# A change to a kernel

A Trainium2 kernel in raw Bass. Each change is traced through the code before it is run; then its result is given, and at the end why.

## The inputs

The reference program's inputs, by name, type and shape:

~~~text
L0_attn_x: float32 [2, 1024, 128]
L0_attn_W_attn: float32 [128, 384]
L0_attn_b_attn: float32 [384]
L0_attn_W_proj: float32 [128, 128]
L0_attn_b_proj: float32 [128]
L0_ffn_weight: float32 [128, 128]
L0_ffn_ln_gamma: float32 [128]
L0_ffn_ln_beta: float32 [128]
L1_attn_Wq: float32 [1024, 128]
L1_attn_Wk: float32 [256, 128]
L1_attn_Wv: float32 [256, 128]
L1_attn_Wo: float32 [128, 1024]
L1_ffn_W_lin: float32 [128, 128]
L1_ffn_b_lin: float32 [128]
L1_ffn_gate_w: float32 [8, 128]
L1_ffn_left: float32 [8, 128, 4]
L1_ffn_right: float32 [8, 4, 128]
~~~

## The kernel

This version passes the check below. Parts that the changes do not touch are left out, as marked.

~~~python
from contextlib import ExitStack
import concourse.bass as bass
from concourse import mybir
F32 = mybir.dt.float32
BF16 = mybir.dt.bfloat16
F32R = mybir.dt.float32r
ALU = mybir.AluOpType
ACT = mybir.ActivationFunctionType
AX = mybir.AxisListType
RED = bass.bass_isa.ReduceOp
P = 128
B, T, C = 2, 1024, 128
NT = B * T // P
TPB = T // P
SPAN = 512
NSPAN = B * T // SPAN
TPS = SPAN // P
H0, D0 = 16, 8
GH = 4
NG = H0 // GH
GROUPS = [(b, g) for b in range(B) for g in range(NG)]
ALIBI_ROWS = 4
QK_ROWS = 9 * D0
MAX_K = 96
EXP_K = MAX_K + 3
VW = 16
STRIP = 32
H1, KV1, D1 = 16, 4, 64
HPG = H1 // KV1
QT = H1 * D1 // P
NCH = B * T // P
PROJ = 2 + QT
PROJ_OF = [range(0, 4), range(4, 8), range(8, PROJ), range(0)]
V_BY_ACT = 0
SIN_SLOTS, TURN_SLOTS = 3, 4
E1, R1, TOPK = 8, 4, 2
GL = E1 + E1 * R1
WCOLS = {}
# ... lines 39 to 45 left out
NW = _at
FRONT = WCOLS["q1"][0]
CCOLS = {}
# ... lines 49 to 53 left out
NC_ = _at
UNITS = [(0, [(0, 0, 512)]), (0, [(1, 1, 384), (3, 3, 128)]), (0, [(2, 2, 256)]),
         (1, [(0, 4, 512)]), (1, [(1, 4, 512)]), (1, [(2, 4, 512)]), (1, [(3, 4, 512)]),
         (1, [(4, 4, 512)]), (1, [(5, 5, 384), (7, 7, 128)]), (1, [(6, 6, 256)])]
NU = len(UNITS)
NSTEP = NU * len(GROUPS)
UNIT_W = [sum(n for _, _, n in segs) for _, segs in UNITS]
MAXU = [[(h, a, 0)] + ([(h, b_, a + 1)] if b_ is not None else [])
        for h in range(GH) for a, b_ in ((7, None), (6, 0), (5, 1), (4, 2))]
MAXU += [[(h, 3, 0), (h + 1, 3, 4)] for h in (0, 2)]
NMAX = len(MAXU)
EARLY = 5
P_SLOTS = 3
ST_BANKS = 3
OP_SLOTS = 3
FIRST_ITEMS = 24
ITEM_RATE = 2.5
LEAD = 16
TAIL_STEP = NSTEP - LEAD + 2
def item_stream():
    out = []
    for n in range(len(GROUPS)):
        for u in range(NMAX):
            out.append(("max", n, u))
            if u == 1 and n:
                out.append(("turn", n - 1, 0))
    out += [("xn2T", b, 0) for b in range(B)] + [("turn", len(GROUPS) - 1, 0)]
    return out, out + [("yt", 0, 0), ("yt", 0, 1), ("yt", 1, 0), ("yT", 0, 0), ("yt", 1, 1), ("proj", 0, 0),
                       ("yT", 1, 0), ("back", 0, 0), ("proj", 1, 0), ("back", 1, 0), ("xn1T", 0, 0)]
MAIN_ITEMS, ITEMS = item_stream()
TURN_AT = {n: k for k, (kind, n, _) in enumerate(ITEMS) if kind == "turn"}
ITEM_AT = {(kind, n): k for k, (kind, n, u) in enumerate(ITEMS) if u == 0}
TRI = []
for _s in range(NSTEP):
    TRI.append((TRI[-1] if TRI else 0) + sum(i0 == j for j, i0, _ in UNITS[_s % NU][1]))
TAIL = len(ITEMS) - len(MAIN_ITEMS)
LN1_STEP = TAIL_STEP + TAIL
def items_of_step(s):
    def upto(s):
        return min(len(MAIN_ITEMS), FIRST_ITEMS + int(ITEM_RATE * s), (s + LEAD) * len(MAIN_ITEMS) // NSTEP) \
            + (TAIL if s == NSTEP - 1 else min(TAIL - 1, max(0, s - TAIL_STEP)))
    return range(upto(s - 1) if s else 0, upto(s))
def step_of(k):
    return next(s for s in range(NSTEP) if k in items_of_step(s))
X2_STEP = NU
FFN_STEP = step_of(len(MAIN_ITEMS) - 1) + 1
def build(nc, x, w, wright, consts, alibi_q, alibi_k, masks, out):
    alibi_q, alibi_k, masks = (v.bitcast(BF16) for v in (alibi_q, alibi_k, masks))
    with ExitStack() as ctx:
        def sb(name, shape, dt=F32, c=ctx):
            return c.enter_context(nc.sbuf_tensor(name, shape, dt))
        def sem(name):
            return ctx.enter_context(nc.semaphore(name))
        PS = ctx.enter_context(nc.psum_tensor("PS", [P, 8, 512], F32))
# ... lines 108 to 111 left out
        W = {n: w_sb[:, a:b] for n, (a, b) in WCOLS.items()}
        K = {n: c_sb[:, a:b] for n, (a, b) in CCOLS.items()}
# ... lines 114 to 141 left out
        rden = sb("rden", [P, 2, TPS * GH], F32, l0)
# ... lines 143 to 145 left out
        l0.close()
        l1 = ExitStack()
        faded = xn[:, 0:QT, :]
        twT = xn[0:E1 * R1, TPB:NT, :].rearrange("p (s n) c -> p s (n c)", s=2)
        oT = sb("oT", [P, 2, QT, SPAN], F32, l1)
        fT = sb("fT", [P, SPAN], F32, l1)
        vdec = sb("vdec", [P, 2, KV1, HPG, D1], F32, l1)
        vk = sb("vk", [P, 2, 2 * KV1 * D1], F32, l1)
        sm = sb("sm", [P, 4, SPAN], F32, l1)
        by_sin = sb("by_sin", [P, SIN_SLOTS, SPAN], F32, l1)
        turned = sb("turned", [P, TURN_SLOTS, SPAN], F32, l1)
        qr = sb("qr", [P, 2, QT, SPAN], F32, l1)
        kr = sb("kr", [P, 2, 2, SPAN], F32, l1)
        q_hi = sb("q_hi", [P, 2, QT, P], F32R, l1)
        q_lo = sb("q_lo", [P, 2, QT, P], F32R, l1)
        k_hi = sb("k_hi", [P, 2, 2, 2, P], F32R, l1)
        k_lo = sb("k_lo", [P, 2, 2, 2, P], F32R, l1)
        qd = sb("qd", [P, 2, QT, P], F32, l1)
        state = sb("state", [P, 2, QT, P], F32, l1)
        l1.close()
        spare, taken = oT[:, 1, :, :].rearrange("p k t -> p (k t)"), [0]
        def of_spare(n, c):
            taken[0] += n * c
            return spare[:, taken[0] - n * c:taken[0]].rearrange("p (n c) -> p n c", n=n)
        gl_sb, ex = of_spare(NT, GL), of_spare(NT, E1)
        sc = of_spare(NT, 2 * E1)
        kept, top, col = of_spare(NT, 2 * E1), of_spare(NT, 8), of_spare(3, NT)
        tw = w_sb[:, WCOLS["attn"][0]:WCOLS["attn"][0] + NT * E1 * R1].rearrange("p (n c) -> p n c", n=NT)
        q_scr = nc.dram_tensor("q_scr", [B, H0, 3 * D0, T], BF16, kind="Internal").ap()
        k_scr = nc.dram_tensor("k_scr", [B, H0, 5 * D0, T], BF16, kind="Internal").ap()
        s_front = sem("s_front")
        s_masks = sem("s_masks")
        s_big = sem("s_big")
# ... lines 179 to 185 left out
        fillD, freeD = sem("fillD"), sem("freeD")
# ... lines 187 to 210 left out
        s_zero = sem("s_zero")
# ... lines 212 to 217 left out
        s_sc, s_sm = sem("s_sc"), sem("s_sm")
# ... lines 219 to 221 left out
        RA, RD = [], []
        FIRST = range(NSPAN // B)
        RA += [("xnT", i) for i in FIRST] + [(name, i) for i in FIRST for name in "qk"]
        RD += [("v", i) for i in FIRST]
        SECOND = range(NSPAN // B, NSPAN)
        UB = [("xnT", i) for i in SECOND] + [(name, i) for i in SECOND for name in "qk"] + [("v", i) for i in SECOND]
        UB_AT = {n: k for k, n in enumerate(UB)}
        def parts_of(k):
            if k < NSPAN:
                return part_a[:, k, :, :]
            t = SPAN * ((k - NSPAN) // 2)
            return part_b[:, k % 2, :, t:t + SPAN]
# ... lines 234 to 238 left out
        POST = []
# ... lines 240 to 244 left out
        PJ = [("p", 0, m) for m in range(PROJ)]
        GATE_CHUNK = 1
        Z = [("vk", 0)]
# ... lines 248 to 264 left out
        def sums(c):
            return c - c // TPB
        def later(c):
            return c - (c + TPB - 1) // TPB
        def fades(c):
            return c - (c + TPB - 1) // TPB - c // TPB
        def states(c):
            return 2 * sums(c)
        def bank_a(k):
            return (k % 4, 4) if k < A1 else (2 + k % 2, 2)
        def wait_rotated(engine, n):
            i, m = divmod(n, PROJ)
            engine.wait_ge(s_kr, 2 * i + min(m, 2))
            if QT * i + max(m - 2, 0):
                engine.wait_ge(s_qr, QT * i + max(m - 2, 0))
# ... lines 280 to 282 left out
        OP_EACH = 16 * (1 + 2 * GH)
        SCR_EACH = 16 * 8 * NSPAN // B
        @block.sync
        def _(sp):
# ... lines 287 to 292 left out
            def store(b, n, a, src, cs):
                for at in ((a,) if n == 0 or a == 2 else (a, a + 3)):
                    dst = (q_scr, k_scr)[n][b, :, D0 * at:D0 * at + D0, cs]
                    sp.dma_start(dst, src).then_inc(s_scr[b], 16)
# ... lines 297 to 312 left out
            def load_m(n):
                slot = n % OP_SLOTS
                sp.wait_ge(s_item_used, TURN_AT[n] + 1)
                for h in range(GH):
                    sp.dma_start(q_op[MAX_K:MAX_K + 3, slot, h, :],
                                 mrow[MAX_K + 3 * h:MAX_K + 3 * h + 3, n % 2, :]).then_inc(s_mop[n % 2], 16)
            def store_parts(ks):
                for k in ks:
                    i, n = divmod(k, 2)
                    b, half = divmod(i, 2)
                    for a in range(3):
                        sp.wait_ge(s_part[a], k + 1)
                        store(b, n, a, parts_of(k)[:, a, :], slice(SPAN * half, SPAN * half + SPAN))
            store_parts(range(NSPAN))
            sp.wait_ge(s_clear, 2)
            for r0, r1, k0 in ((0, ALIBI_ROWS, 0), (MAX_K, EXP_K, ALIBI_ROWS)):
                rows = alibi_k[k0:k0 + r1 - r0].rearrange("r (o t) -> r o t", o=1)
                sp.dma_start(k_op[r0:r1, :, :, :].rearrange("r s h t -> r (s h) t"),
                             rows.broadcast_to([r1 - r0, OP_SLOTS * GH, T])).then_inc(s_kconst, 16)
            for n in range(OP_SLOTS):
                load_ops(n)
# ... lines 334 to 344 left out
            def turn_halves(i, ms):
                if i == NSPAN:
                    return
                for m in ms:
                    n = PROJ * i + m
                    sp.wait_ge(s_pj_free, PJ_at[("p", i, m)] + 1)
                    if n >= TURN_SLOTS:
                        wait_rotated(sp, n - TURN_SLOTS + 1)
                    for odd in range(2):
                        sp.dma_start(turned[odd:P:2, n % TURN_SLOTS, :], by_sin[1 - odd:P:2, n % SIN_SLOTS, :]).then_inc(s_turned[n % TURN_SLOTS], 16)
            def store_out(i):
                sp.wait_ge(s_pj_free, PJ_at[("back", i)] + 1)
                sp.dma_start(ot[:, TPS * i:TPS * i + TPS, :], x_sb[:, TPS * i:TPS * i + TPS, :]).then_inc(s_out, 16)
# ... lines 358 to 366 left out
        def _(pe):
            mm, tr = nc.tensor.matmul, nc.tensor.transpose
            def unit_a(name):
                k = A_at[name]
                bank, banks = bank_a(k)
                if k >= banks:
                    pe.wait_ge(freeA, k - banks + 1)
                return PS[:, bank, :]
            def unit_d(name):
                k = D_at[name]
                if k >= 4:
                    pe.wait_ge(freeD, k - 3)
                return PS[:, 4 + k % 4, :]
# ... lines 380 to 386 left out
            for i in FIRST:
                pe.wait_ge(freeA, A_at[("xnT", i)] + 1)
                cs = slice(SPAN * i, SPAN * i + SPAN)
                for n, name in enumerate("qk"):
                    mm(unit_a((name, i)), W["attn"][:, C * n:C * n + C], xnT[:, cs], start=True, stop=True).then_inc(fillA, 1)
                ps = unit_d(("v", i))
                for j in range(TPS):
# ... lines 394 to 535 left out
            def turn_heads(i, g):
                b, half = divmod(i, 2)
                ps = unit_d(("yt", i, g))
                for j in range(TPS):
                    last = tr(ps[:, P * j:P * j + P],
                              yacc[:, NG * b + g, SPAN * half + P * j:SPAN * half + P * j + P], W["ident"])
                last.then_inc(fillD, 1)
            def outputs_turned(i):
                ps = unit_a(("yT", i))
                pe.wait_ge(freeD, D_at[("yt", i, NG - 1)] + 1)
                for j in range(TPS):
                    last = tr(ps[:, P * j:P * j + P], y[:, i % 2, j, :], W["ident"])
                last.then_inc(fillA, 1)
            def project(i):
                ps = unit_a(("proj", i))
                mm(ps, wq_c[:, :], xn2T[:, SPAN * i:SPAN * i + SPAN], start=True, stop=False)
                pe.wait_ge(freeA, A_at[("yT", i)] + 1)
                mm(ps, W["proj"], yT[:, i % 2, :], start=False, stop=True).then_inc(fillA, 1)
            def back(i):
                pe.wait_ge(freeA, A_at[("proj", i)] + 1)
                ps = unit_d(("back", i))
                for j in range(TPS):
                    last = tr(ps[:, P * j:P * j + P], sT[:, i % 2, P * j:P * j + P], W["ident"])
                last.then_inc(fillD, 1)
            def bank01(name):
                k = PJ_at[name]
                if k >= 2:
                    pe.wait_ge(s_pj_free, k - 1)
                return PS[:, k % 2, :]
            def bank7(name):
                k = Z_at[name]
                if k:
                    pe.wait_ge(s_zf, k)
                return PS[:, 7, :]
            def project1(i, ms):
                if i == NSPAN:
                    return
                for m in ms:
                    w = W["k1"][:, P * m:P * m + P] if m < 2 else W["q1"][:, P * (m - 2):P * (m - 2) + P]
                    mm(bank01(("p", i, m)), w, xnT[:, SPAN * i:SPAN * i + SPAN], start=True, stop=True).then_inc(s_pj, 1)
            def chunk_vk(c):
                if c == NCH:
                    return
                i, ch = divmod(c, TPS)
                ps = bank7(("vk", c))
                mm(ps[:, 0:KV1 * D1], xnT[:, P * c:P * c + P], W["v1"], start=True, stop=True)
                pe.wait_ge(s_kr, 2 * (i + 1))
                for pr in range(2):
                    last = tr(ps[:, KV1 * D1 + P * pr:KV1 * D1 + P * pr + P], kr[:, i % 2, pr, P * ch:P * ch + P], W["ident"])
                last.then_inc(s_z, 1)
            def score(c, g):
                i, ch = divmod(c, TPS)
                m = KV1 * c + g
                if m >= 2:
                    pe.wait_ge(s_sm, m - 1)
                if g % 2 == 0:
                    pe.wait_ge(s_hi, 4 * c + 3 + g // 2)
                    pe.wait_ge(s_lo, 4 * c + 3 + g // 2)
                out_ = PS[:, 2 + m % 2, :].rearrange("p (a t) -> p a t", a=HPG)
                tiles = slice(HPG * (g // 2), HPG * (g // 2) + HPG)
                for n, (k_part, q_part) in enumerate(((k_hi, q_hi), (k_hi, q_lo), (k_lo, q_hi))):
                    last = mm(out_, k_part[:, c % 2, g // 2, g % 2, :], q_part[:, c % 2, tiles, :], start=(n == 0), stop=(n == 2))
                last.then_inc(s_sc, 1)
            def mix(c, pr):
                first = c % TPB == 0
                if c:
                    pe.wait_ge(s_oT, 2 * c + pr - 1)
                pe.wait_ge(s_zf, Z_at[("vk", c)] + 1)
                for q in range(2):
                    g = 2 * pr + q
                    m = KV1 * c + g
                    pe.wait_ge(s_sm, m + 1)
                    last = mm(PS[D1 * q:D1 * q + D1, 4 + pr, :], vk[:, c % 2, D1 * g:D1 * g + D1], sm[:, m % 4, :],
                              start=True, stop=first, skip_group_check=True)
                if not first:
                    pe.wait_ge(s_qd, later(c + 1))
                    pe.wait_ge(s_state, states(c))
                    for a in range(HPG):
                        last = mm(PS[:, 4 + pr, P * a:P * a + P], state[:, c % 2, HPG * pr + a, :],
                                  qd[:, c % 2, HPG * pr + a, :], start=False, stop=True, skip_group_check=True)
                last.then_inc(s_o, 1)
            def kv_sums(c):
                if c % TPB == TPB - 1:
                    return
                pe.wait_ge(s_vd, (KV1 - V_BY_ACT) * (sums(c) + 1))
                pe.wait_ge(s_vd_a, HPG * V_BY_ACT * (sums(c) + 1))
                if c:
                    pe.wait_ge(s_state, states(c))
                for g in range(KV1):
                    pr, q = divmod(g, 2)
                    last = mm(PS[D1 * q:D1 * q + D1, 6, 256 * pr:256 * pr + 256],
                              vk[:, c % 2, KV1 * D1 + D1 * g:KV1 * D1 + D1 * g + D1],
                              vdec[:, c % 2, g, :, :].rearrange("p h e -> p (h e)"), start=True, stop=True,
                              skip_group_check=True)
                last.then_inc(s_kv, 1)
            def span_out(i):
                ps = bank7(("out", i))
                cs = slice(SPAN * i, SPAN * i + SPAN)
                mm(ps, W["lin1"], xnT[:, cs], start=True, stop=False)
                pe.wait_ge(s_zf, Z_at[("twT", i)] + 1)
                mm(ps, right_sb[:, :], twT[:, i % 2, :], start=False, stop=False)
                pe.wait_ge(s_oT, 2 * TPS * (i + 1))
                for kt in range(QT):
                    last = mm(ps, W["wo1"][:, C * kt:C * kt + C], oT[:, i % 2, kt, :], start=False, stop=(kt == QT - 1))
                last.then_inc(s_z, 1)
            def span_back(i):
                ps = bank01(("back", i))
                pe.wait_ge(s_zf, Z_at[("out", i)] + 1)
                for j in range(TPS):
                    last = tr(ps[:, P * j:P * j + P], fT[:, P * j:P * j + P], W["ident"])
                last.then_inc(s_pj, 1)
            def turn_late(i):
                ps = bank7(("xn1T", i))
                pe.wait_ge(s_xn, NT + TPS * (i + 1))
                for j in range(TPS):
                    last = tr(ps[:, P * j:P * j + P], xn[:, TPS * i + j, :], W["ident"])
                last.then_inc(s_z, 1)
            def gate(i):
                ps = bank01(("gl", i))
                if i in SECOND:
                    pe.wait_ge(s_zf, Z_at[("xn1T", i)] + 1)
                for j in range(TPS):
                    last = mm(ps[:, GL * j:GL * j + GL], xnT[:, SPAN * i + P * j:SPAN * i + P * j + P], W["gl1"],
                              start=True, stop=True)
                last.then_inc(s_pj, 1)
            def turn_weighted(i):
                ps = bank7(("twT", i))
                pe.wait_ge(s_tw, 1)
                for j in range(TPS):
                    last = tr(ps[0:E1 * R1, P * j:P * j + P], tw[:, TPS * i + j, :], W["ident"])
                last.then_inc(s_z, 1)
            pe.wait_ge(s_big, 48)
            for name in POST:
                if name[0] == "yt":
                    turn_heads(*name[1:])
                elif name[0] == "p":
                    project1(0, name[2:])
                else:
                    {"yT": outputs_turned, "proj": project, "back": back}[name[0]](name[1])
            pe.wait_ge(freeA, len(RA))
            pe.wait_ge(freeD, len(RD))
            pe.wait_ge(s_zero, 3)
            chunk_vk(0)
            for c in range(NCH):
                i, ch = divmod(c, TPS)
                f = PROJ_OF[ch]
                score(c, 0)
                if ch == 0 and i:
                    turn_weighted(i - 1)
                score(c, 1)
                if ch == 0 and i:
                    span_out(i - 1)
                if c == GATE_CHUNK:
                    turn_late(SECOND[0])
                project1(i + 1, f[0:1])
                score(c, 2)
                mix(c, 0)
                score(c, 3)
                if c == GATE_CHUNK:
                    turn_late(SECOND[1])
                project1(i + 1, f[1:3])
                mix(c, 1)
                kv_sums(c)
                project1(i + 1, f[3:])
                if ch == 1 and i:
                    span_back(i - 1)
                if c == GATE_CHUNK:
                    for j in range(NSPAN):
                        gate(j)
                chunk_vk(c + 1)
# ... lines 706 to 709 left out
        def _(v):
            n_dve = [0]
            vec = nc.vector
            def link(ins):
                n_dve[0] += 1
                ins.then_inc(dve, 1)
                v.wait_ge(dve, n_dve[0])
            def note(ins):
                n_dve[0] += 1
                return ins.then_inc(dve, 1)
            def settle():
                v.wait_ge(dve, n_dve[0])
            def moments(b, eps, load=False):
                tiles = range(TPB * b, TPB * b + TPB)
                for i in tiles:
                    if load and i % TPS == 0:
                        v.wait_ge(s_x[i // TPS], 16)
                    note(vec.bn_stats(out=stats[:, i, :], in_=x_sb[:, i, :]))
                settle()
                for i in tiles:
                    note(vec.bn_aggr(out=mv[:, i, :], in_=stats[:, i, :]))
                settle()
                t = slice(tiles[0], tiles[-1] + 1)
                vec.tensor_scalar(std[:, t], mv[:, t, 1], eps, None, ALU.add).then_inc(s_var, 1)
            def normalise(b, turn):
                v.wait_ge(s_std, turn + 1)
                t = slice(TPB * b, TPB * b + TPB)
                link(vec.reciprocal(rstd[:, t], rstd[:, t]))
                for i in range(TPB * b, TPB * b + TPB):
                    vec.tensor_scalar(xn[:, i, :], x_sb[:, i, :], mv[:, i, 0:1], rstd[:, i:i + 1],
                                      ALU.subtract, ALU.mult).then_inc(s_xn, 1)
            def wait_d(name):
                k = D_at[name]
                v.wait_ge(fillD, k + 1)
                return PS[:, 4 + k % 4, :]
            def left(k):
                v.wait_ge(s_part[0], k + 1)
                vec.tensor_tensor(rest[:, k, :], rest[:, k, :], part_a[:, k, 0, :], ALU.subtract).then_inc(s_left, 1)
            def third(k):
                v.wait_ge(s_part[1], k + 1)
                vec.tensor_tensor(part_a[:, k, 2, :], rest[:, k, :], part_a[:, k, 1, :], ALU.subtract).then_inc(s_part[2], 1)
            def bias_v(t0, ps):
                n = ps.shape[1]
                return vec.tensor_tensor(vaug[:, t0:t0 + n, :, 0:D0], ps.rearrange("p n (h d) -> p n h d", d=D0),
                                         W["bv"].rearrange("p (a h d) -> p a h d", a=1, d=D0).broadcast_to([P, n, H0, D0]),
                                         ALU.add)
# ... lines 756 to 775 left out
            def largest():
                v.wait_ge(s_item_used, len(MAIN_ITEMS))
                link(vec.tensor_reduce(small[:, 0:1], W["ffn0"], AX.X, ALU.add, apply_absolute_value=True))
                vec.tensor_reduce(small[:, 1:2], xn2T[:, :], AX.X, ALU.max, apply_absolute_value=True).then_inc(s_gmax, 1)
# ... lines 780 to 792 left out
            def quantise():
                top_q = 128.0 - 1e-5
                for h in range(B):
                    cs = slice(T * h, T * h + T)
                    link(vec.tensor_scalar(xn2T[:, cs], xn2T[:, cs], small[:, 5:6], top_q, ALU.mult, ALU.min))
                    vec.tensor_scalar(xn2T[:, cs], xn2T[:, cs], -top_q, None, ALU.max).then_inc(s_clip, 1)
# ... lines 799 to 847 left out
            def normalise_heads(i, g, ps):
                ps = ps.rearrange("p (m w) -> p m w", w=STRIP)
                link(vec.reciprocal(rden[:, g % 2, :], ps[:, :, D0]))
                return vec.tensor_tensor(y[:, i % 2, :, GH * D0 * g:GH * D0 * (g + 1)].rearrange("p n (h d) -> p n h d", d=D0),
                                         ps[:, :, 0:D0].rearrange("p (n h) d -> p n h d", h=GH),
                                         rden[:, g % 2, :].rearrange("p (n h a) -> p n h a", h=GH, a=1)
                                         .broadcast_to([P, TPS, GH, D0]), ALU.mult)
            def add_to_x(i, ps):
                xs = x_sb[:, TPS * i:TPS * i + TPS, :]
                return vec.tensor_tensor(xs, ps.rearrange("p (n c) -> p n c", n=TPS), xs, ALU.add)
            def acc(s):
                n, u = divmod(s, NU)
                if u in (2, 9):
                    v.wait_ge(s_pv, s + 1)
                    half = UNITS[u][0]
                    if u == 2 and n in (0, NSPAN - 1):
                        v.wait_ge(s_scr[n > 0], SCR_EACH)
                    vec.tensor_copy(yacc[:, n, SPAN * half:SPAN * half + SPAN], PS[:, 7, :]).then_inc(s_acc, 1)
# ... lines 866 to 883 left out
            def after_attention():
                v.wait_ge(s_big, 48)
                for name in POST:
                    if name[0] == "yt":
                        normalise_heads(*name[1:], wait_d(name)).then_inc(freeD, 1)
                        v.wait_ge(freeD, D_at[name] + 1)
                    elif name[0] == "back":
                        add_to_x(name[1], wait_d(name)).then_inc(freeD, 1)
                    elif name[0] == "p":
                        rope(0, name[2:])
                v.wait_ge(freeD, len(RD))
            wide = lambda a: a.rearrange("p (n o) -> p n o", o=1).broadcast_to([P, NT, E1])
            def gate_logits():
                for i in range(NSPAN):
                    k = PJ_at[("gl", i)]
                    v.wait_ge(s_pj, k + 1)
                    vec.tensor_copy(gl_sb[:, TPS * i:TPS * i + TPS, :],
                                    PS[:, k % 2, 0:TPS * GL].rearrange("p (n c) -> p n c", n=TPS)).then_inc(s_pj_free, 1)
                v.wait_ge(s_pj_free, PJ_at[("gl", NSPAN - 1)] + 1)
                link(vec.tensor_reduce(col[:, 0, :], gl_sb[:, :, 0:E1], AX.X, ALU.max))
                vec.tensor_tensor(ex[:, :, :], gl_sb[:, :, 0:E1], wide(col[:, 0, :]), ALU.subtract).then_inc(s_glx, 1)
            def gate_weights():
                v.wait_ge(s_ex, 1)
                link(vec.tensor_reduce(col[:, 1, :], ex[:, :, :], AX.X, ALU.add))
                link(vec.reciprocal(col[:, 2, :], col[:, 1, :]))
                link(vec.memset(sc[:, :, E1:], -1.0))
                link(vec.tensor_tensor(sc[:, :, 0:E1], ex[:, :, :], wide(col[:, 2, :]), ALU.mult))
                for i in range(NT):
                    note(vec.max(top[:, i, :], sc[:, i, :]))
                settle()
            def gate_products():
                link(vec.memset(top[:, :, TOPK:8], -1.0))
                for i in range(NT):
                    note(vec.match_replace(kept[:, i, :], top[:, i, :], sc[:, i, :], 0.0))
                settle()
                link(vec.tensor_tensor(kept[:, :, 0:E1], sc[:, :, 0:E1], kept[:, :, 0:E1], ALU.subtract))
                vec.tensor_tensor(tw[:, :, :].rearrange("p n (e r) -> p n e r", r=R1),
                                  gl_sb[:, :, E1:].rearrange("p n (e r) -> p n e r", r=R1),
                                  kept[:, :, 0:E1].rearrange("p n (e o) -> p n e o", o=1).broadcast_to([P, NT, E1, R1]),
                                  ALU.mult).then_inc(s_tw, 1)
            def rope(i, ms):
                if i == NSPAN:
                    return
                for m in ms:
                    n = PROJ * i + m
                    k = PJ_at[("p", i, m)]
                    v.wait_ge(s_pj, k + 1)
                    if i >= 2 and m == 0:
                        v.wait_ge(s_o, 2 * TPS * (i - 1))
                        v.wait_ge(s_z, Z_at[("vk", TPS * (i - 1) - 1)] + 1)
                        v.wait_ge(s_hi, 4 * TPS * (i - 1))
                        v.wait_ge(s_lo, 4 * TPS * (i - 1))
                    t = slice(SPAN * (i % 2), SPAN * (i % 2) + SPAN)
                    dst = kr[:, i % 2, m, :] if m < 2 else qr[:, i % 2, m - 2, :]
                    note(vec.tensor_tensor(dst, PS[:, k % 2, :], K["cos"][:, t], ALU.mult))
                    if n >= SIN_SLOTS:
                        q, slot = divmod(n - SIN_SLOTS, TURN_SLOTS)
                        v.wait_ge(s_turned[slot], 32 * (q + 1))
                    vec.tensor_tensor(by_sin[:, n % SIN_SLOTS, :], PS[:, k % 2, :], K["sin"][:, t],
                                      ALU.mult).then_inc(s_pj_free, 1)
            def masked(c, g):
                m = KV1 * c + g
                v.wait_ge(s_sc, m + 1)
                if m >= 4:
                    v.wait_ge(s_o, (m - 4) // 2 + 1)
                vec.tensor_tensor(sm[:, m % 4, :], PS[:, 2 + m % 2, :], K["decay"][:, SPAN * g:SPAN * g + SPAN], ALU.mult).then_inc(s_sm, 1)
            def low_parts(c, pairs):
                if c == NCH:
                    return
                i, ch = divmod(c, TPS)
                t = slice(P * ch, P * ch + P)
                for pr in pairs:
                    v.wait_ge(s_hi, 4 * c + 3 + pr)
                    if c >= 2:
                        v.wait_ge(s_sc, KV1 * (c - 1))
                    tiles = slice(HPG * pr, HPG * pr + HPG)
                    vec.tensor_tensor(q_lo[:, c % 2, tiles, :], qr[:, i % 2, tiles, t], q_hi[:, c % 2, tiles, :].bitcast(F32),
                                      ALU.subtract).then_inc(s_lo, 1)
                    for q in range(2 if pr == 0 else 0):
                        rows = slice(D1 * q, D1 * q + D1)
                        vec.tensor_tensor(k_lo[rows, c % 2, :, q, :], kr[rows, i % 2, :, t],
                                          k_hi[rows, c % 2, :, q, :].bitcast(F32), ALU.subtract).then_inc(s_lo, 1)
            def advance(c):
                if c % TPB == TPB - 1:
                    return
                v.wait_ge(s_kv, sums(c + 1))
                v.wait_ge(s_o, 2 * (c + 1))
                if c % TPB:
                    v.wait_ge(s_faded, fades(c + 1))
                for q in range(2):
                    rows = slice(D1 * q, D1 * q + D1)
                    new = PS[rows, 6, :].rearrange("p (k e) -> p k e", e=D1)
                    dst = state[rows, (c + 1) % 2, :, rows]
                    if c % TPB == 0:
                        vec.tensor_copy(dst, new).then_inc(s_state, 1)
                    else:
                        vec.tensor_tensor(dst, new, faded[rows, :, rows], ALU.add).then_inc(s_state, 1)
            def span_back(i):
                k = PJ_at[("back", i)]
                v.wait_ge(s_pj, k + 1)
                xs = x_sb[:, TPS * i:TPS * i + TPS, :]
                vec.tensor_tensor(xs, PS[:, k % 2, :].rearrange("p (n c) -> p n c", n=TPS), xs, ALU.add).then_inc(s_pj_free, 1)
            after_attention()
            v.wait_ge(s_zero, 3)
            low_parts(0, (0,))
            for c in range(NCH):
                i, ch = divmod(c, TPS)
                f = PROJ_OF[ch]
                masked(c, 0)
                masked(c, 1)
                if ch == 0:
                    low_parts(c, (1,))
                rope(i + 1, f[0:1])
                masked(c, 2)
                if ch < TPS - 1:
                    low_parts(c + 1, (0, 1))
# ... lines 1000 to 1018 left out
        def _(a):
            sca = nc.scalar
            def wait_a(name):
                k = A_at[name]
                a.wait_ge(fillA, k + 1)
                return PS[:, bank_a(k)[0], :]
            def root(turn, dst=rstd, tiles=range(NT)):
                a.wait_ge(s_var, turn + 1)
                part_ = slice(tiles[0], tiles[-1] + 1)
                sca.activation(dst[:, part_], std[:, part_], ACT.Sqrt).then_inc(s_std, 1)
            def second(k):
                a.wait_ge(s_left, k + 1)
                sca.copy(parts_of(k)[:, 1, :], rest[:, k % NSPAN, :]).then_inc(s_part[1], 1)
            def split_first(k, ps):
                return sca.activation(rest[:, k % NSPAN, :], ps, ACT.Identity, bias=W["bk"] if k % 2 else small[:, 7:8],
                                      scale=1.0 if k % 2 else float(D0) ** -0.5)
            root(0, tiles=range(TPB))
            for i in FIRST:
                sca.copy(xnT[:, SPAN * i:SPAN * i + SPAN], wait_a(("xnT", i))).then_inc(freeA, 1)
            a.wait_ge(s_front, 16)
            a.wait_ge(s_bq, 1)
            for k in range(NSPAN):
# ... lines 1041 to 1043 left out
                a.wait_ge(freeA, A_at[("qk"[n], i)] + 1)
                sca.copy(part_a[:, k, 0, :], rest[:, k, :]).then_inc(s_part[0], 1)
                if k:
                    second(k - 1)
# ... lines 1048 to 1050 left out
            for k, (name, i) in enumerate(UB):
                a.wait_ge(s_unit, k + 1)
                ps = PS[:, k % 3, :]
                if name == "xnT":
                    sca.copy(xnT[:, SPAN * i:SPAN * i + SPAN], ps).then_inc(s_unit_used, 1)
                elif name == "v":
                    a.wait_ge(s_vaug, 2)
                    sca.copy(vaug[:, TPS * i:TPS * i + TPS, :, 0:D0],
                             ps.rearrange("p (n h d) -> p n h d", n=TPS, d=D0)).then_inc(s_unit_used, 1)
                else:
                    m = 2 * i + "qk".index(name)
                    a.wait_ge(s_part[2], NSPAN)
                    split_first(m, ps).then_inc(s_unit_used, 1)
                    a.wait_ge(s_unit_used, k + 1)
                    sca.copy(parts_of(m)[:, 0, :], rest[:, m - NSPAN, :]).then_inc(s_part[0], 1)
                    if m > NSPAN:
                        second(m - 1)
                    if m == 2 * NSPAN - 1:
                        second(m)
            for s in range(NSTEP):
# ... lines 1071 to 1073 left out
                for h in range(GH):
                    k = GH * s + h
                    a.wait_ge(s_st, k + 1)
                    sca.activation(prob[:, s % P_SLOTS, h, 0:UNIT_W[u]], PS[:, k % ST_BANKS, 0:UNIT_W[u]],
                                   ACT.Exp).then_inc(s_exp, 1)
                if s == LN1_STEP:
                    root(B + 1, tiles=range(TPB))
            for i in SECOND:
                sca.copy(yT[:, i % 2, :], wait_a(("yT", i))).then_inc(freeA, 1)
                sca.activation(sT[:, i % 2, :], wait_a(("proj", i)), ACT.Identity, bias=W["bproj"]).then_inc(freeA, 1)
            a.wait_ge(s_big, 48)
            def high_parts(c, pairs):
                if c == NCH:
                    return
                i, ch = divmod(c, TPS)
                t = slice(P * ch, P * ch + P)
                for pr in pairs:
                    if ch == 0:
                        a.wait_ge(s_kr, 2 * (i + 1))
                        a.wait_ge(s_qr, QT * i + HPG * (pr + 1))
                    if c >= 2:
                        a.wait_ge(s_sc, KV1 * (c - 1))
                        a.wait_ge(s_lo, 4 * (c - 1))
                    tiles = slice(HPG * pr, HPG * pr + HPG)
                    sca.copy(q_hi[:, c % 2, tiles, :], qr[:, i % 2, tiles, t]).then_inc(s_hi, 1)
                    for q in range(2 if pr == 0 else 0):
                        rows = slice(D1 * q, D1 * q + D1)
                        sca.copy(k_hi[rows, c % 2, :, q, :], kr[rows, i % 2, :, t]).then_inc(s_hi, 1)
            def chunk_vk(c):
                if c == NCH:
                    return
                k = Z_at[("vk", c)]
                a.wait_ge(s_z, k + 1)
                if c >= 2:
                    a.wait_ge(s_vd, (KV1 - V_BY_ACT) * sums(c - 1))
                    a.wait_ge(s_kv, sums(c - 1))
                    a.wait_ge(s_o, 2 * (c - 1))
                sca.copy(vk[:, c % 2, :], PS[:, 7, :]).then_inc(s_zf, 1)
            def fade_v(c):
                if c % TPB == TPB - 1 or c == NCH:
                    return
                a.wait_ge(s_zf, Z_at[("vk", c)] + 1)
                if c >= 2:
                    a.wait_ge(s_kv, sums(c - 1))
                for h in range(HPG * V_BY_ACT):
                    g = h // HPG
                    sca.mul(vdec[:, c % 2, g, h % HPG, :], vk[:, c % 2, D1 * g:D1 * g + D1],
                            K["kdec"][:, h:h + 1]).then_inc(s_vd_a, 1)
            def span_out(i):
                k = Z_at[("out", i)]
                a.wait_ge(s_z, k + 1)
                if i:
                    a.wait_ge(s_pj, PJ_at[("back", i - 1)] + 1)
                sca.activation(fT[:, :], PS[:, 7, :], ACT.Identity, bias=W["blin"]).then_inc(s_zf, 1)
            def bank7_to(name, dst, rows=P):
                a.wait_ge(s_z, Z_at[name] + 1)
                sca.copy(dst, PS[0:rows, 7, :]).then_inc(s_zf, 1)
            def weighted(i):
                bank7_to(("twT", i), twT[:, i % 2, :], rows=E1 * R1)
            a.wait_ge(s_zero, 1)
            for op in (k_hi, k_lo):
                sca.copy(op[:, :, :, :, :].rearrange("p s a q t -> p (s a q t)"),
                         state[:, 0, :, :].rearrange("p k t -> p (k t)")).then_inc(s_zero, 1)
            a.wait_ge(s_zero, 3)
            high_parts(0, (0,))
            chunk_vk(0)
            fade_v(0)
            for c in range(NCH):
                i, ch = divmod(c, TPS)
                if ch == 0:
                    high_parts(c, (1,))
                if ch == 0 and i:
                    weighted(i - 1)
                    span_out(i - 1)
                if ch < TPS - 1:
                    high_parts(c + 1, (0, 1))
                for pr in range(2):
                    if pr == 1 and ch == TPS - 1:
                        high_parts(c + 1, (0,))
                    if c == GATE_CHUNK:
                        j = SECOND[pr]
                        bank7_to(("xn1T", j), xnT[:, SPAN * j:SPAN * j + SPAN])
                    a.wait_ge(s_o, 2 * c + pr + 1)
                    if i >= 2 and ch == 0 and pr == 0:
                        a.wait_ge(s_z, Z_at[("out", i - 2)] + 1)
                    sca.copy(oT[:, i % 2, HPG * pr:HPG * pr + HPG, P * ch:P * ch + P],
                             PS[:, 4 + pr, :].rearrange("p (k t) -> p k t", k=HPG)).then_inc(s_oT, 1)
                if c == GATE_CHUNK - 1:
                    root(B + 2, tiles=range(TPB, NT))
                if c == GATE_CHUNK:
                    a.wait_ge(s_glx, 1)
                    sca.activation(ex[:, :, :], ex[:, :, :], ACT.Exp).then_inc(s_ex, 1)
                chunk_vk(c + 1)
                fade_v(c + 1)
# ... lines 1168 to 1170 left out
        def _(g_):
# ... lines 1172 to 1177 left out
            for k in range(NSPAN, 2 * NSPAN):
                left = rest[:, k - NSPAN, :]
                g_.wait_ge(s_part[0], k + 1)
                po.tensor_tensor(left, left, parts_of(k)[:, 0, :], ALU.subtract).then_inc(s_left, 1)
                g_.wait_ge(s_part[1], k + 1)
                g_.wait_ge(s_left, k + 1)
                po.tensor_tensor(parts_of(k)[:, 2, :], left, parts_of(k)[:, 1, :], ALU.subtract).then_inc(s_part[2], 1)
            def normalise_again(j):
                if j == 0:
                    g_.wait_ge(s_rstd2, 1)
                    g_.wait_ge(s_unit, UB_AT["xnT", SECOND[-1]] + 1)
                po.tensor_scalar(xn[:, j, :], xn[:, j, :], rstd2[:, j:j + 1], None, ALU.mult).then_inc(s_xn2, 1)
            def whole_sums():
                g_.wait_ge(s_gmax, 1)
                po.partition_all_reduce(small[:, 2:3], small[:, 0:1], P, RED.add).then_inc(s_gall, 1)
                po.partition_all_reduce(small[:, 3:4], small[:, 1:2], P, RED.max).then_inc(s_gall, 1)
# ... lines 1194 to 1208 left out
            g_.wait_ge(s_big, 48)
            po.memset(state[:, :, :, :], 0.0).then_inc(s_zero, 1)
            def rotate(i, ms):
                if i == NSPAN:
                    return
                for m in ms:
                    n = PROJ * i + m
                    g_.wait_ge(s_turned[n % TURN_SLOTS], 32 * (n // TURN_SLOTS + 1))
                    dst, done = (kr[:, i % 2, m, :], s_kr) if m < 2 else (qr[:, i % 2, m - 2, :], s_qr)
                    po.tensor_tensor(dst, dst, turned[:, n % TURN_SLOTS, :], ALU.add).then_inc(done, 1)
            def fade_q(c):
                if c % TPB == 0:
                    return
                i, ch = divmod(c, TPS)
                g_.wait_ge(s_qr, QT * (i + 1))
                if c >= 2:
                    g_.wait_ge(s_o, 2 * (c - 1))
                po.tensor_tensor(qd[:, c % 2, :, :], qr[:, i % 2, :, P * ch:P * ch + P],
                                 K["qdec"].rearrange("p (k t) -> p k t", k=QT), ALU.mult).then_inc(s_qd, 1)
            def fade_v(c):
                if c % TPB == TPB - 1:
                    return
                kdec = K["kdec"].rearrange("p (g h o) -> p g h o", g=KV1, o=1)
                g_.wait_ge(s_zf, Z_at[("vk", c)] + 1)
                if c >= 2:
                    g_.wait_ge(s_kv, sums(c - 1))
                for g in range(V_BY_ACT, KV1):
                    po.tensor_tensor(vdec[:, c % 2, g, :, :],
                                     vk[:, c % 2, D1 * g:D1 * g + D1].rearrange("p (o e) -> p o e", o=1).broadcast_to([P, HPG, D1]),
                                     kdec[:, g, :, :].broadcast_to([P, HPG, D1]), ALU.mult).then_inc(s_vd, 1)
            def fade_state(c):
                if c % TPB in (0, TPB - 1):
                    return
                g_.wait_ge(s_state, states(c))
                fade = K["blkdec"].rearrange("p (m o) -> p m o", o=1).broadcast_to([P, 2 * QT, D1])
                po.tensor_tensor(faded[:, :, :].rearrange("p k (q e) -> p (k q) e", q=2),
                                 state[:, c % 2, :, :].rearrange("p k (q e) -> p (k q) e", q=2), fade, ALU.mult).then_inc(s_faded, 1)
            rotate(0, range(PROJ))
            fade_v(0)
# ... lines 1248 to 1258 left out
def _tile_heads():
    import numpy as np
    return np.arange(H1).reshape(KV1 // 2, 2, HPG).transpose(0, 2, 1).reshape(QT, 2)
def _layer_1_constants():
# ... lines 1263 to 1265 left out
    cos = np.tile(np.repeat(np.cos(angle), 2, axis=0), (2, 1))
    sin = np.sin(angle)
    sin = np.tile(np.stack([sin, -sin], axis=1).reshape(D1, T), (2, 1))
# ... lines 1269 to 1272 left out
    tiles = _tile_heads()
# ... lines 1274 to 1278 left out
def _layer_0_constants():
    import numpy as np
    bf = lambda v: (v.astype(np.float32).view(np.uint32) >> 16).astype(np.uint16)
    t = np.arange(T)
    coarse, fine = t // 4 * 4, t % 4
    one = np.ones(T)
    k_rows = np.stack([coarse, fine, one, one, one, one, one])
    q_rows = np.stack([[s * one, s * one, -s * coarse, -s * fine] for s in 0.5 ** np.arange(1, H0 + 1)])
    row = np.arange(P)
    masks = np.stack([np.eye(P), np.where(row[None, :] > row[:, None], -1e30, 0.0)], axis=1)
    return bf(q_rows), bf(k_rows), bf(masks)
def kernel(**inputs):
# ... lines 1291 to 1295 left out
    def paired(wt, heads):
        return wt.reshape(heads, 2, D1 // 2, C).transpose(0, 2, 1, 3).reshape(heads * D1, C)
# ... lines 1298 to 1318 left out
    args = [nc.dram_tensor(n, v.shape, mybir.dt.from_np(v.dtype), kind="ExternalInput").ap() for n, v in arrays.items()]
    args.append(nc.dram_tensor("out_dram", (B * T, C), F32, kind="ExternalOutput").ap())
# ... lines 1321 to 1324 left out
~~~

## The check

Each version is built for the chip and then run in the instruction-level simulator with its race detector on. The run must end, and the outputs must be finite and agree with the reference within bounds. A version can fail by a data race, a semaphore race, a deadlock, NaN or inf, wrong values, a read of memory that it has not written, or a refusal by the build. The simulator fills memory that was never written with NaN and refuses most reads of bytes that still belong to an earlier tile.

## Change 1, to the kernel above

~~~diff
--- before.py
+++ after.py
@@ -158,8 +158,9 @@
         kr = sb("kr", [P, 2, 2, SPAN], F32, l1)
         q_hi = sb("q_hi", [P, 2, QT, P], F32R, l1)
         q_lo = sb("q_lo", [P, 2, QT, P], F32R, l1)
-        k_hi = sb("k_hi", [P, 2, 2, 2, P], F32R, l1)
-        k_lo = sb("k_lo", [P, 2, 2, 2, P], F32R, l1)
+        k_hi = sb("k_hi", [P, 2, 2, P], F32R, l1)
+        k_lo = sb("k_lo", [P, 2, 2, P], F32R, l1)
+        sb("apart", [P, T], F32, l1)
         qd = sb("qd", [P, 2, QT, P], F32, l1)
         state = sb("state", [P, 2, QT, P], F32, l1)
         l1.close()
@@ -583,19 +584,20 @@
                 for pr in range(2):
                     last = tr(ps[:, KV1 * D1 + P * pr:KV1 * D1 + P * pr + P], kr[:, i % 2, pr, P * ch:P * ch + P], W["ident"])
                 last.then_inc(s_z, 1)
-            def score(c, g):
-                i, ch = divmod(c, TPS)
-                m = KV1 * c + g
+            def score_pair(c, pr):
+                m = KV1 * c + 2 * pr
                 if m >= 2:
-                    pe.wait_ge(s_sm, m - 1)
-                if g % 2 == 0:
-                    pe.wait_ge(s_hi, 4 * c + 3 + g // 2)
-                    pe.wait_ge(s_lo, 4 * c + 3 + g // 2)
-                out_ = PS[:, 2 + m % 2, :].rearrange("p (a t) -> p a t", a=HPG)
-                tiles = slice(HPG * (g // 2), HPG * (g // 2) + HPG)
+                    pe.wait_ge(s_sm, m)
+                pe.wait_ge(s_hi, 3 * c + 2 + pr)
+                pe.wait_ge(s_lo, 3 * c + 2 + pr)
+                tiles = slice(HPG * pr, HPG * pr + HPG)
                 for n, (k_part, q_part) in enumerate(((k_hi, q_hi), (k_hi, q_lo), (k_lo, q_hi))):
-                    last = mm(out_, k_part[:, c % 2, g // 2, g % 2, :], q_part[:, c % 2, tiles, :], start=(n == 0), stop=(n == 2))
-                last.then_inc(s_sc, 1)
+                    for q in range(2):
+                        rows = slice(D1 * q, D1 * q + D1)
+                        last = mm(PS[:, 2 + q, :].rearrange("p (a t) -> p a t", a=HPG), k_part[rows, c % 2, pr, :],
+                                  q_part[rows, c % 2, tiles, :], start=(n == 0), stop=(n == 2))
+                        if n == 2:
+                            last.then_inc(s_sc, 1)
             def mix(c, pr):
                 first = c % TPB == 0
                 if c:
@@ -674,23 +676,21 @@
                     {"yT": outputs_turned, "proj": project, "back": back}[name[0]](name[1])
             pe.wait_ge(freeA, len(RA))
             pe.wait_ge(freeD, len(RD))
-            pe.wait_ge(s_zero, 3)
+            pe.wait_ge(s_zero, 1)
             chunk_vk(0)
             for c in range(NCH):
                 i, ch = divmod(c, TPS)
                 f = PROJ_OF[ch]
-                score(c, 0)
+                score_pair(c, 0)
                 if ch == 0 and i:
                     turn_weighted(i - 1)
-                score(c, 1)
                 if ch == 0 and i:
                     span_out(i - 1)
                 if c == GATE_CHUNK:
                     turn_late(SECOND[0])
                 project1(i + 1, f[0:1])
-                score(c, 2)
+                score_pair(c, 1)
                 mix(c, 0)
-                score(c, 3)
                 if c == GATE_CHUNK:
                     turn_late(SECOND[1])
                 project1(i + 1, f[1:3])
@@ -931,8 +931,8 @@
                     if i >= 2 and m == 0:
                         v.wait_ge(s_o, 2 * TPS * (i - 1))
                         v.wait_ge(s_z, Z_at[("vk", TPS * (i - 1) - 1)] + 1)
-                        v.wait_ge(s_hi, 4 * TPS * (i - 1))
-                        v.wait_ge(s_lo, 4 * TPS * (i - 1))
+                        v.wait_ge(s_hi, 3 * TPS * (i - 1))
+                        v.wait_ge(s_lo, 3 * TPS * (i - 1))
                     t = slice(SPAN * (i % 2), SPAN * (i % 2) + SPAN)
                     dst = kr[:, i % 2, m, :] if m < 2 else qr[:, i % 2, m - 2, :]
                     note(vec.tensor_tensor(dst, PS[:, k % 2, :], K["cos"][:, t], ALU.mult))
@@ -953,16 +953,15 @@
                 i, ch = divmod(c, TPS)
                 t = slice(P * ch, P * ch + P)
                 for pr in pairs:
-                    v.wait_ge(s_hi, 4 * c + 3 + pr)
+                    v.wait_ge(s_hi, 3 * c + 2 + pr)
                     if c >= 2:
                         v.wait_ge(s_sc, KV1 * (c - 1))
                     tiles = slice(HPG * pr, HPG * pr + HPG)
                     vec.tensor_tensor(q_lo[:, c % 2, tiles, :], qr[:, i % 2, tiles, t], q_hi[:, c % 2, tiles, :].bitcast(F32),
                                       ALU.subtract).then_inc(s_lo, 1)
-                    for q in range(2 if pr == 0 else 0):
-                        rows = slice(D1 * q, D1 * q + D1)
-                        vec.tensor_tensor(k_lo[rows, c % 2, :, q, :], kr[rows, i % 2, :, t],
-                                          k_hi[rows, c % 2, :, q, :].bitcast(F32), ALU.subtract).then_inc(s_lo, 1)
+                    if pr == 0:
+                        vec.tensor_tensor(k_lo[:, c % 2, :, :], kr[:, i % 2, :, t], k_hi[:, c % 2, :, :].bitcast(F32),
+                                          ALU.subtract).then_inc(s_lo, 1)
             def advance(c):
                 if c % TPB == TPB - 1:
                     return
@@ -984,7 +983,7 @@
                 xs = x_sb[:, TPS * i:TPS * i + TPS, :]
                 vec.tensor_tensor(xs, PS[:, k % 2, :].rearrange("p (n c) -> p n c", n=TPS), xs, ALU.add).then_inc(s_pj_free, 1)
             after_attention()
-            v.wait_ge(s_zero, 3)
+            v.wait_ge(s_zero, 1)
             low_parts(0, (0,))
             for c in range(NCH):
                 i, ch = divmod(c, TPS)
@@ -1093,12 +1092,11 @@
                         a.wait_ge(s_qr, QT * i + HPG * (pr + 1))
                     if c >= 2:
                         a.wait_ge(s_sc, KV1 * (c - 1))
-                        a.wait_ge(s_lo, 4 * (c - 1))
+                        a.wait_ge(s_lo, 3 * (c - 1))
                     tiles = slice(HPG * pr, HPG * pr + HPG)
                     sca.copy(q_hi[:, c % 2, tiles, :], qr[:, i % 2, tiles, t]).then_inc(s_hi, 1)
-                    for q in range(2 if pr == 0 else 0):
-                        rows = slice(D1 * q, D1 * q + D1)
-                        sca.copy(k_hi[rows, c % 2, :, q, :], kr[rows, i % 2, :, t]).then_inc(s_hi, 1)
+                    if pr == 0:
+                        sca.copy(k_hi[:, c % 2, :, :], kr[:, i % 2, :, t]).then_inc(s_hi, 1)
             def chunk_vk(c):
                 if c == NCH:
                     return
@@ -1131,10 +1129,6 @@
             def weighted(i):
                 bank7_to(("twT", i), twT[:, i % 2, :], rows=E1 * R1)
             a.wait_ge(s_zero, 1)
-            for op in (k_hi, k_lo):
-                sca.copy(op[:, :, :, :, :].rearrange("p s a q t -> p (s a q t)"),
-                         state[:, 0, :, :].rearrange("p k t -> p (k t)")).then_inc(s_zero, 1)
-            a.wait_ge(s_zero, 3)
             high_parts(0, (0,))
             chunk_vk(0)
             fade_v(0)
~~~

### Trace

1. Hunks in order.
 - Allocation: `k_hi` and `k_lo` lose an axis, `[P, 2, 2, 2, P]` to `[P, 2, 2, P]`; a new buffer `apart` of `[P, T]` F32 follows them.
 - PE: `score(c, g)` becomes `score_pair(c, pr)`, with 64-row operands, banks 2 and 3, and `s_sm`, `s_hi`, `s_lo`, `s_sc`.
 - PE main: the `s_zero` wait goes from 3 to 1; four score calls become two, and the second pair precedes `mix(c, 0)`.
 - Vector `rope`: thresholds `4 * TPS` become `3 * TPS`.
 - Vector `low_parts`: threshold `3 * c + 2 + pr`; one `k_lo` write replaces two half-row writes.
 - Vector start: `s_zero` wait 3 to 1.
 - ACT `high_parts`: `s_lo` threshold `3 * (c - 1)`; one `k_hi` copy.
 - ACT start: the two zeroing copies and their `s_zero` wait are removed.

2. Space and addresses. The old `k_hi` took 2·2·2·128·4 = 4096 bytes per partition, as did `k_lo`: 8192 together. Now the two take 2048 each and `apart` takes 1024·4 = 4096: again 8192. `qd` and `state` keep their places. `apart` is never accessed, so it cannot be read unwritten. No growth.

3. Does the new `k_lo` lie on bytes that layer 0 may still use? It occupies the second half of the old `k_hi`. The old first writer there was the ACT zero copy after `a.wait_ge(s_zero, 1)`. The new first writer is Vector, in `low_parts(0, (0,))`, after `v.wait_ge(s_hi, 2)`. The second `s_hi` increment comes from the ACT `k_hi` copy, issued after that same `s_zero` wait and also after `s_kr` 2 and `s_qr` 4. The ACT queue is strict FIFO, and the increment fires on completion. The new write therefore comes behind the old ordering point.

4. Arithmetic. Before, the stationary operand was `k_part[:, c % 2, g // 2, g % 2, :]`, whose rows outside `D1*q` to `D1*q + D1` were zero. The contraction over 128 rows thus summed only the rows of half q. Now both operands are cut to `rows = slice(D1 * q, D1 * q + D1)`, and `kr[:, i % 2, pr, t]` holds the same 64 values there. For g = 3: pr = 1, q = 1, rows 64 to 127, tiles 4 to 7. The old code gave `g // 2` = 1, `g % 2` = 1 and the same tiles. Same products, without the zero terms. No zeros remain necessary, since every row of each new operand is written.

5. Are the operands legal? Stationary is [64, 128] and moving is [64, 4, 128], both starting at partition 0 or both at 64. The output has 128 partitions and 512 fp32, which is one bank. The Trainium skill's TensorE page allows row positions at 0/32/64/96 matching the operands' start. Both operands are F32R, as before. The ACT copy has matching `[P, 2, 128]` shapes, and so has the `k_lo` subtraction, with both inputs on partition 0. None of these breaks a stated rule.

6. Can the two row tiles collide in PSUM? The Trainium skill's PSUM page warns that different row tiles must not write one bank at once. Here q = 0 always writes `PS[:, 2, :]` and q = 1 always `PS[:, 3, :]`. The three passes interleave 2, 3, 2, 3, 2, 3. `start=(n == 0)` on q = 1 clears bits of bank 3 only, so bank 2's sum stays intact. Neighbouring matmuls write banks 0, 1, 7, 6 or 4 and 5. This question closes on bank numbers.

7. Bank reuse against Vector. The masked index is `m = KV1 * c + g` and it reads `2 + m % 2`; since `KV1*c + 2*pr` is even, q = 0 is bank 2 and q = 1 is bank 3. `score_pair` waits `s_sm >= m`.
 - c = 0, pr = 0: no wait. Earlier users of banks 2 and 3 are covered by `freeA` at `len(RA)`.
 - c = 0, pr = 1: m = 2, both masks finished.
 - c = 7, pr = 1: m = 30, masks 0 to 29 finished.
 - c = 15, pr = 1: m = 62, masks 0 to 61 finished.
 Both banks are free each time. `s_sc` rises first for bank 2 and then for bank 3; matmuls complete in program order, so `masked(c, 0)` at `4c + 1` reads bank 2 finished while PE may still write bank 3, a different bank.

8. Counts of `s_hi` and `s_lo`. One chunk now gives q pr0, k, q pr1: values 3c+1, 3c+2, 3c+3. The waits `3 * c + 2 + pr` are 2 and 3 for c = 0, 23 and 24 for c = 7, 47 and 48 for c = 15; each covers q and k of pr 0, or q of pr 1. Each semaphore has one incrementing engine in these lines. `a.wait_ge(s_lo, 3 * (c - 1))` covers chunks 0 to c−2; for c = 2 it is 3, so chunk 0's Vector reads of slot 0 are over. `s_sc >= 4 * (c - 1)` covers PE's reads of that slot. In `rope`, i = 2 needs 12, which is chunks 0 to 3, the readers of `kr` and `qr` slot 0; i = 3 needs 24. These match.

9. Does the new PE order deadlock? `score_pair(c, 0)` wants `s_sm` 4c; `mix(c-1, 1)` already waited for `s_sm` 4(c−1)+3+1 = 4c earlier on PE, so nothing is added. `score_pair(c, 1)` wants 4c+2, supplied by `masked(c, 0)` and `masked(c, 1)`, both enabled by pair 0. It also wants `s_lo` 3c+3; at ch = 0 that comes from `low_parts(c, (1,))`, straight after `masked(c, 1)` and before `rope`. At other chunks the printed `low_parts(c + 1, (0, 1))` made it in the previous trip. `masked(c, 2)` and `masked(c, 3)` need `s_o` at 2c, reached by `mix(c-1, 1)`. Moving pair 1 ahead of `mix(c, 0)` leaves no cycle.

10. What went with the removed zeroing? PE and Vector no longer learn from `s_zero` 3 that ACT had passed its start. PE's `freeA` wait covers ACT's last reads of its A banks, and `freeD` covers Vector's reads. Vector's first write to `sm` follows `s_sc`, behind PE's wait on `s_hi`, so prior ACT work is complete. `state` remains zeroed by the GpSimd memset: increment 1 is still awaited by PE, ACT and Vector, and its off-diagonal blocks are never rewritten by `advance`. Lines 1000 to 1018, the rest of Vector's loop, are left out and set down nothing here.

11. Forecast. No fault was met. The riskiest new access is the pair of 64-row F32R matmuls writing banks 2 and 3 side by side. It is closed by the fixed `PS[:, 2 + q, :]` and by `pe.wait_ge(s_sm, m)`. The remaining doubt is builder treatment of F32R row tiles. The version is expected to pass.

Verdict before the run: it passes the check (chance of passing: 86 in 100).

### Result

The version passed the check. It also gave the right result on a Trainium2 chip.

## Why change 1 passed

A near version failed with a data race:

~~~text
RaceCondition: Single-core race (core 0)
WRITE(rden) without proper synchronization with prior op WRITE(state) which is Pool instruction #101, but this WRITE is only synchronized with Pool instructions through #100.
Prior Instruction I-6536 :  PL Memset wait:S[s_big]>=48 out=[dt.float32@state_set:[[2048, 128], [1, 2048]]] mode=Const constant=0  update:S[s_zero]++1
Current Instruction I-4584 : DVE Reciprocal wait:S[fillD]>=3 out=[dt.float32@rden_set:[[32, 128], [1, 16]]] in=[dt.float32@PS_set+3080:[[4096, 128], [32, 16]]]  update:S[dve]++1
~~~

From that version to this one:

~~~diff
--- before.py
+++ after.py
@@ -161,4 +161,5 @@
         k_hi = sb("k_hi", [P, 2, 2, P], F32R, l1)
         k_lo = sb("k_lo", [P, 2, 2, P], F32R, l1)
+        sb("apart", [P, T], F32, l1)
         qd = sb("qd", [P, 2, QT, P], F32, l1)
         state = sb("state", [P, 2, QT, P], F32, l1)
~~~

The easiest place to break was the layout. `l0.close()` frees layer 0's buffers, and the layer 1 buffers take their addresses from that point, so `state` can land on bytes that layer 0 still uses. Shrinking `k_hi` and `k_lo` frees 2·2048 = 4096 bytes per partition. `sb("apart", [P, T], F32, l1)` takes exactly 1024·4 = 4096, so `qd` and `state` stay where the passing kernel had them.

The near version lacks only that line, so both slide down by 4096 bytes. Its message names the pair: the Pool memset #101, which writes all 2048 fp32 per partition of `state` after `s_big` reaches 48, and the DVE reciprocal in `normalise_heads`, which writes 16 fp32 of `rden` after `fillD` reaches 3. The wait directly in front of `po.memset(state...)` is `g_.wait_ge(s_big, 48)`. A `fillD` threshold of 3 is the third D unit, the first after the two `v` units in `RD`. By `RD` that is `("yt", 2, 0)`, which `after_attention` handles through `wait_d` and `normalise_heads`. The message shows that this reciprocal is not ordered behind the memset, and `v.wait_ge(s_zero, 1)` comes only later, after `after_attention()`. In the passing version the separation is by address, not by a semaphore. The conflict between `state` and `rden` comes from the message; the shift of 4096 bytes follows from the code's allocation sizes. The absolute addresses cannot be computed, because layer 0 allocations are left out. The near version on a chip: not run.

The trace in hindsight. The forecast was right. Step 2 decided the layout: 8192 bytes before, 8192 after, "`qd` and `state` keep their places". It treated this as space and never asked whose layer 0 bytes `state` would otherwise meet; step 10 kept the memset but did not set it beside Vector's `rden` writes, and step 11 named the row-tile matmuls as riskiest. The result settles the doubt over 64-row F32R operands: the build, the simulator and the chip run all accepted them. Steps 2 and 10 left the unprinted layer 0 allocations and Vector's `rden` writes alone.

To carry over. When buffers shrink in a region laid over an earlier phase's freed buffers, recompute the address of every later buffer, and check its first write against the earlier phase's last accesses; an unused buffer may be what keeps them apart.
